# Folding the hi/lo value sums into the output projection: per-head scaling on the scalar engine, a two-head transpose and an accumulating projection with row-duplicated output weights

A Trainium2 kernel in raw Bass, reviewed for correctness before it was run.

## The reference

~~~python
import numpy as np
import jax
import jax.numpy as jnp
def _softmax(x, axis=-1):
    return jax.nn.softmax(x, axis=axis)
def _gelu(x):
    return jax.nn.gelu(x, approximate=True)
def _silu(x):
    return jax.nn.silu(x)
def _sigmoid(x):
    return jax.nn.sigmoid(x)
def _layernorm(x, axis=-1, eps=1e-05):
    m = jnp.mean(x, axis=axis, keepdims=True)
    v = jnp.var(x, axis=axis, keepdims=True)
    return (x - m) / jnp.sqrt(v + eps)
def _scatter_add(tgt, idx, src, axis=0):
    return tgt.at[idx].add(src)
def _segment_sum(src, seg, n):
    return jax.ops.segment_sum(src, seg, n)
kernel_name = 'mk_adj_resnorm_d1_adj_r2_b04e58'
def setup_inputs(seed: int=0):
    np.random.seed(seed)
    _w = jnp.asarray
    def _rec_inputs():
        import jax
        import jax.numpy as jnp
        _gk = jax.random.key(seed)
        x = -0.0005207 + 1.001 * jax.random.normal(jax.random.fold_in(_gk, 1), (4096, 128), jnp.float32)
        _a = jax.random.bernoulli(jax.random.fold_in(_gk, 2), 0.000976562, (4096, 4096))
        _a = jnp.logical_or(_a, jnp.swapaxes(_a, -1, -2))
        _a = jnp.logical_or(_a, jnp.eye(4096, dtype=bool))
        adj = _a.astype(jnp.int32)
        return (x, adj)
    x, adj = _rec_inputs()
    def _L0_gnn_setup():
        import jax, jax.numpy as jnp
        import numpy as np
        SIZE_U = 2048
        SIZE_V = 2048
        N = SIZE_U + SIZE_V
        D_IN = 128
        QK_DIM = 128
        V_DIM = 128
        HEADS = 2
        DH = QK_DIM // HEADS
        DV = V_DIM // HEADS
        SCALE = DH ** (-0.5)
        NEG_INF = -9000000000000000.0
        key = jax.random.key(seed)
        ks = jax.random.split(key, 8)
        s = 1.0 / np.sqrt(D_IN)
        x = jax.random.normal(ks[0], (N, D_IN), jnp.float32)
        adj = jax.random.randint(ks[1], (N, N), 0, 2, jnp.int32)
        Wq = jax.random.normal(ks[2], (D_IN, QK_DIM), jnp.float32) * s
        Wk = jax.random.normal(ks[3], (D_IN, QK_DIM), jnp.float32) * s
        Wv = jax.random.normal(ks[4], (D_IN, V_DIM), jnp.float32) * s
        weightr = jax.random.normal(ks[5], (V_DIM, V_DIM), jnp.float32) * s
        weightd = jax.random.normal(ks[6], (V_DIM, V_DIM), jnp.float32) * s
        bias = jnp.zeros((V_DIM,), jnp.float32)
        return {'x': x, 'adj': adj, 'Wq': Wq, 'Wk': Wk, 'Wv': Wv, 'weightr': weightr, 'weightd': weightd, 'bias': bias}
    _L0_gnn_all = _L0_gnn_setup()
    _L0_gnn_in = {k: v for k, v in _L0_gnn_all.items() if k in ('Wq', 'Wk', 'Wv', 'weightr', 'weightd', 'bias')}
    del _L0_gnn_all
    return {'x': x, 'adj': adj, 'L0_gnn_Wq': _L0_gnn_in['Wq'], 'L0_gnn_Wk': _L0_gnn_in['Wk'], 'L0_gnn_Wv': _L0_gnn_in['Wv'], 'L0_gnn_weightr': _L0_gnn_in['weightr'], 'L0_gnn_weightd': _L0_gnn_in['weightd'], 'L0_gnn_bias': _L0_gnn_in['bias']}
def reference(x, adj, L0_gnn_Wq, L0_gnn_Wk, L0_gnn_Wv, L0_gnn_weightr, L0_gnn_weightd, L0_gnn_bias):
    import jax
    import jax.numpy as jnp
    def _L0_gnn_ref(x, adj, Wq, Wk, Wv, weightr, weightd, bias):
        import jax, jax.numpy as jnp
        import numpy as np
        SIZE_U = 2048
        SIZE_V = 2048
        N = SIZE_U + SIZE_V
        D_IN = 128
        QK_DIM = 128
        V_DIM = 128
        HEADS = 2
        DH = QK_DIM // HEADS
        DV = V_DIM // HEADS
        SCALE = DH ** (-0.5)
        NEG_INF = -9000000000000000.0
        q = (x @ Wq).reshape(N, HEADS, DH)
        k = (x @ Wk).reshape(N, HEADS, DH)
        v = (x @ Wv).reshape(N, HEADS, DV)
        scores = jnp.einsum('nhd,mhd->hnm', q * SCALE, k)
        scores = jnp.where(adj[None, :, :] > 0, scores, NEG_INF)
        attn = jax.nn.softmax(scores, axis=-1)
        sat = jnp.einsum('hnm,mhd->nhd', attn, v).reshape(N, V_DIM)
        out = jnp.concatenate([sat[:SIZE_U] @ weightr, sat[SIZE_U:] @ weightd], axis=0)
        out = out + bias
        return jax.nn.leaky_relu(out, negative_slope=0.01)
    x = _layernorm(x + _L0_gnn_ref(x, adj, L0_gnn_Wq, L0_gnn_Wk, L0_gnn_Wv, L0_gnn_weightr, L0_gnn_weightd, L0_gnn_bias), axis=-1)
    return x
_drawn_inputs = setup_inputs
def setup_inputs(seed=0):
    import zlib
    import numpy as np
    out = dict(_drawn_inputs(seed))
    spreads = {'L0_gnn_bias': (0.0, 0.1)}
    factors = {}
    for name, (base, spread) in spreads.items():
        noise = np.random.default_rng([zlib.crc32(name.encode()), seed]).standard_normal(out[name].shape)
        drawn = base * np.exp(spread * noise) if base else spread * noise
        out[name] = jnp.asarray(drawn.astype(out[name].dtype))
    for name, factor in factors.items():
        out[name] = (out[name] * factor).astype(out[name].dtype)
    return out
~~~

## The kernel before

This version passed the check below.

~~~python
from contextlib import ExitStack
import concourse.bass as bass
from concourse import mybir
ALU = mybir.AluOpType
ACT = mybir.ActivationFunctionType
AX = mybir.AxisListType
F32 = mybir.dt.float32
F16 = mybir.dt.float16
BF16 = mybir.dt.bfloat16
I32 = mybir.dt.int32
P = 128
CHUNK = 512
BLOCKS = CHUNK // P
HEADS = 2
DH = 64
SCALE = DH ** -0.5
SLOPE = 0.01
EPS = 1e-5
MASKED = -(2.0 ** 100)
LIMIT = 2.0 ** 14
LIFT = 10.0
STEP = 2
WARM_BANKS = 6
def gnn_layer(nc, x, adj, wq, wk, wv, weightr, weightd, bias, out):
    N, D = x.shape
    TILES = N // P
    PAIRS = TILES // 2
    CH = N // CHUNK
    STEPS = CH // STEP
    WIDTH = STEP * CHUNK
    PAIR_STEPS = 4 * STEPS
    AHEAD = 2 * CH
    TURN_AHEAD = 2
    assert D == P and HEADS * DH == P and STEPS == 4
    x_tiles = x.rearrange("(t p) d -> p t d", p=P)
    adj_tiles = adj.rearrange("(t p) m -> p t m", p=P)
    out_tiles = out.rearrange("(t p) d -> p t d", p=P)
    X_LOADS = 4
    with ExitStack() as ctx:
        def sb(name, shape, dt):
            return ctx.enter_context(nc.sbuf_tensor(name, shape, dt))
        def sem(name):
            return ctx.enter_context(nc.semaphore(name))
        x_rows = sb("x_rows", [P, TILES, P], F32)
        x_cols = sb("x_cols", [P, N], F32)
        w_in = sb("w_in", [P, 3, P], F32)
        w_q_twice = sb("w_q_twice", [P, HEADS, 2, DH], F32)
        w_out = sb("w_out", [P, 2, P], F32)
        bias_rows = sb("bias_rows", [P, P], F32)
        ident = sb("ident", [P, P], F32)
        q_hi = sb("q_hi", [P, HEADS, N], F16)
        q_lo = sb("q_lo", [P, HEADS, N], F16)
        k_split = sb("k_split", [P, HEADS, N], F16)
        v_split = sb("v_split", [P, TILES, HEADS, 2, DH], F16)
        adj_in = sb("adj_in", [P, 2, N], I32)
        mask = sb("mask", [P, 2, N], BF16)
        rows = sb("rows", [P, HEADS, N], F32)
        p_hi = sb("p_hi", [P, 4, WIDTH], F16)
        p_lo = sb("p_lo", [P, 4, WIDTH], F16)
        k_hi_stage = p_hi[:, :, :].rearrange("p s c -> p (s c)")
        k_lo_stage = p_lo[:, :, :].rearrange("p s c -> p (s c)")
        q_stage = x_cols[:, :].bitcast(F16).rearrange("p (c s k) -> p c s k", s=2, k=CHUNK)
        maxes = sb("maxes", [P, HEADS, CH], F32)
        top = sb("top", [P, HEADS], F32)
        shift = sb("shift", [P, HEADS], F32)
        sums = sb("sums", [P, 2, HEADS, STEPS], F32)
        total = sb("total", [P, 2, HEADS], F32)
        inverse = sb("inverse", [P, 2, HEADS], F32)
        side = sb("side", [P, HEADS, DH], F32)
        sat = sb("sat", [P, HEADS * DH], F32)
        sat_cols = sb("sat_cols", [P, P], F32)
        projected_sat = sb("projected_sat", [P, P], F32)
        linear = sb("linear", [P, P], F32)
        active = sb("active", [P, P], F32)
        resid = sb("resid", [P, 2, P], F32)
        stats = sb("stats", [P, 6], F32)
        moments = sb("moments", [P, 2, 2], F32)
        rstd = sb("rstd", [P, 2], F32)
        offset = sb("offset", [P, 2], F32)
        power = sb("power", [P, 1], F32)
        normed = sb("normed", [P, 2, P], F32)
        peaks = sb("peaks", [P, 8], F32)
        peaks_all = sb("peaks_all", [P, 8], F32)
        x_peak = sb("x_peak", [P, 1], F32)
        bounds = sb("bounds", [P, 3], F32)
        pow2 = sb("pow2", [P, 3], F32)
        recip2 = sb("recip2", [P, 3], F32)
        factors = sb("factors", [P, 3], F32)
        qk_pow2 = sb("qk_pow2", [P, 1], F32)
        exp_scale = sb("exp_scale", [P, 1], F32)
        neg_scale = sb("neg_scale", [P, 1], F32)
        v_back = sb("v_back", [P, 1], F32)
        ps = ctx.enter_context(nc.psum_tensor("ps", [P, 8, CHUNK], F32))
        SCORE, TURN, SAT = 0, 2, 6
        SIDE_T, SIDE_P = P, 2 * P
        x_loaded = [sem(f"x_loaded{i}") for i in range(X_LOADS)]
        weights_loaded = sem("weights_loaded")
        twice_loaded = sem("twice_loaded")
        ends_loaded = sem("ends_loaded")
        adj_loaded = [sem(f"adj_loaded{i}") for i in range(2)]
        ident_ready = sem("ident_ready")
        power_ready = sem("power_ready")
        peaks_ready = sem("peaks_ready")
        peaks_shared = sem("peaks_shared")
        w_out_ready = sem("w_out_ready")
        setup = sem("setup")
        x_turned = sem("x_turned")
        x_taken = sem("x_taken")
        projected = sem("projected")
        hi_split = sem("hi_split")
        lo_split = sem("lo_split")
        k_placed = [sem(f"k_placed{i}") for i in range(STEPS)]
        k_placed_second = sem("k_placed_second")
        q_placed = sem("q_placed")
        masked = sem("masked")
        scored = sem("scored")
        scores_taken = sem("scores_taken")
        tops_ready = sem("tops_ready")
        shifts_ready = sem("shifts_ready")
        probs_ready = sem("probs_ready")
        turned = sem("turned")
        hi_ready = sem("hi_ready")
        lo_ready = sem("lo_ready")
        attended = sem("attended")
        totals_ready = sem("totals_ready")
        inverse_ready = sem("inverse_ready")
        side_ready = sem("side_ready")
        merged = sem("merged")
        sat_turned = sem("sat_turned")
        sat_ready = sem("sat_ready")
        sat_projected = sem("sat_projected")
        projection_ready = sem("projection_ready")
        linear_ready = sem("linear_ready")
        active_ready = sem("active_ready")
        resid_ready = sem("resid_ready")
        stats_ready = sem("stats_ready")
        moments_ready = sem("moments_ready")
        rstd_ready = sem("rstd_ready")
        offset_ready = sem("offset_ready")
        normed_ready = sem("normed_ready")
        stored = [sem(f"stored{i}") for i in range(2)]
        SETUP_STEPS = 10
        carrier = {name: sem(f"carrier_{name}") for name in ("DVE", "Pool")}
        def wait(eng, s, value):
            if not isinstance(value, int) or value > 0:
                eng.wait_ge(s, value)
        jobs = [("q first", 0, 0, 1)] + [("k", None, c, STEP) for c in range(0, CH, STEP)]
        early = len(jobs)
        jobs += [("q first", 1, 0, 1)] + [("v", None, c, STEP) for c in range(0, CH, STEP)]
        jobs += [("q", None, 1, STEP - 1)] + [("q", None, c, STEP) for c in range(STEP, CH, STEP)]
        groups = [[("score", STEP * i + j) for j in range(STEP)] for i in range(AHEAD // STEP)]
        late = [("job", n) for n in range(early, len(jobs))]
        assert len(late) == len(groups) + 1
        warm = [("job", n) for n in range(early)]
        warm_pe = warm + groups[0] + late[:1]
        for i, group in enumerate(groups):
            warm = warm + group + late[i:i + 1]
            if i > 0:
                warm_pe = warm_pe + late[i:i + 1] + group
        warm, warm_pe = warm + late[-1:], warm_pe + late[-1:]
        def wait_apart(eng, s, value):
            eng.wait_ge(s, value)
            if not isinstance(value, int):
                eng.sem_inc(carrier[eng.engine.name], 1)
        def turned_probs(s):
            bank = TURN + STEP * (s % 2)
            return ps[:, bank:bank + STEP, :].rearrange("p b c -> p (b c)")
        def bank_of(n):
            return 2 + (2 * n + CH) % WARM_BANKS
        def projection(n, chunks):
            return ps[:, bank_of(n):bank_of(n) + chunks, :].rearrange("p b c -> p (b c)")
        x_flat = x_rows[:, :, :].rearrange("p t d -> p (t d)")
        block = ctx.enter_context(nc.Block())
        @block.sync
        def _(sp):
            def load_adj(t, q, par):
                wait(sp, masked, STEPS * (t - 1) if not isinstance(t, int) or t >= 2 else 0)
                sp.dma_start(adj_in[:, par, :], adj_tiles[:, t, :]).then_inc(adj_loaded[par], 16)
            def store(t, par):
                sp.wait_ge(normed_ready, t + 1)
                sp.dma_start(out_tiles[:, t, :], normed[:, par, :]).then_inc(stored[par], 16)
            per = TILES // X_LOADS
            for i in range(X_LOADS):
                sp.dma_start(x_rows[:, i * per:(i + 1) * per, :], x_tiles[:, i * per:(i + 1) * per, :])\
                  .then_inc(x_loaded[i], 16)
            for i, w in enumerate((wq, wk, wv)):
                sp.dma_start(w_in[:, i, :], w).then_inc(weights_loaded, 16)
            for r in range(2):
                sp.dma_start(w_q_twice[:, :, r, :], wq.rearrange("i (h d) -> i h d", h=HEADS)).then_inc(twice_loaded, 16)
            load_adj(0, 0, 0)
            sp.dma_start(w_out[:, 0, :], weightr).then_inc(ends_loaded, 16)
            sp.dma_start(w_out[:, 1, :], weightd).then_inc(ends_loaded, 16)
            sp.dma_start(bias_rows[:, :], bias.partition_broadcast(P)).then_inc(ends_loaded, 16)
            LAG = 5
            for c in range(0, CH, STEP):
                cols = slice(c * CHUNK, (c + STEP) * CHUNK)
                for half, (ready, stage) in enumerate(((hi_split, k_hi_stage), (lo_split, k_lo_stage))):
                    sp.wait_ge(ready, jobs.index(("k", None, c, STEP)) + 1)
                    sp.dma_start(k_split[half * DH:(half + 1) * DH, 0, cols], stage[0:DH, cols])\
                      .then_inc(k_placed[c // STEP], 16)
            for half, stage in enumerate((k_hi_stage, k_lo_stage)):
                sp.dma_start(k_split[half * DH:(half + 1) * DH, 1, :], stage[DH:P, :]).then_inc(k_placed_second, 16)
            load_adj(1, 0, 1)
            load_adj(2, 1, 0)
            for part, (ready, q_part) in enumerate(((hi_split, q_hi), (lo_split, q_lo))):
                sp.wait_ge(ready, len(jobs))
                for half in range(2):
                    for h in range(HEADS):
                        sp.dma_start(q_part[half * DH:(half + 1) * DH, h, CHUNK:].rearrange("p (c k) -> p c k", k=CHUNK),
                                     q_stage[h * DH:(h + 1) * DH, 1:, part, :]).then_inc(q_placed, 16)
            for t in range(3, 6):
                load_adj(t, t // 2, t % 2)
                if t >= LAG:
                    store(t - LAG, (t - LAG) % 2)
            with sp.Fori(3, PAIRS) as q:
                for r in range(2):
                    load_adj(2 * q + r, q, r)
                    store(2 * q + r - LAG, (r - LAG) % 2)
            for t in range(TILES - LAG, TILES):
                store(t, t % 2)
            sp.wait_ge(stored[0], 16 * PAIRS)
            sp.wait_ge(stored[1], 16 * PAIRS)
        @block.gpsimd
        def _(pool):
            nc.gpsimd.memset(ident[:, :], 0.0).then_inc(ident_ready, 1)
            pool.wait_ge(ident_ready, 1)
            nc.gpsimd.affine_select(out=ident[:, :], in_=ident[:, :], compare_op=ALU.not_equal, fill=1.0,
                                    base=0, pattern=[[-1, P]], channel_multiplier=1).then_inc(ident_ready, 1)
            nc.gpsimd.memset(power[:, :], -0.5).then_inc(power_ready, 1)
            pool.wait_ge(peaks_ready, X_LOADS + 2)
            nc.gpsimd.partition_all_reduce(peaks_all[:, :], peaks[:, :], P, bass.bass_isa.ReduceOp.max)\
              .then_inc(peaks_shared, 1)
            def make_mask(t, q, par, part):
                if part == 0:
                    if not isinstance(t, int) or t >= 2:
                        wait_apart(pool, scores_taken, 2 * CH * (t - 1))
                    wait_apart(pool, adj_loaded[par], 16 * (q + 1))
                c = slice(part * WIDTH, (part + 1) * WIDTH)
                nc.gpsimd.tensor_scalar(mask[:, par, c], adj_in[:, par, c], 0.0, MASKED, ALU.is_le, ALU.mult)\
                  .then_inc(masked, 1)
            def add_bias(t):
                pool.wait_ge(projection_ready, t + 1)
                wait(pool, active_ready, t)
                nc.gpsimd.tensor_tensor(linear[:, :], projected_sat[:, :], bias_rows[:, :], ALU.add)\
                  .then_inc(linear_ready, 1)
            def add_x(t, par):
                pool.wait_ge(active_ready, t + 1)
                nc.gpsimd.tensor_tensor(resid[:, par, :], active[:, :], x_flat[:, bass.ds(t * P, P)], ALU.add)\
                  .then_inc(resid_ready, 1)
            def inverse_deviation(t, par):
                pool.wait_ge(moments_ready, 2 * t + 2)
                nc.gpsimd.tensor_tensor(rstd[:, par:par + 1], moments[:, par, 1:2], power[:, :], ALU.pow)\
                  .then_inc(rstd_ready, 1)
            def mask_pair(q):
                for r in range(2):
                    t = 2 * q + r
                    first = isinstance(t, int) and t < 4
                    if isinstance(t, int) and t == 0:
                        pool.wait_ge(masked, STEPS)
                        continue
                    for part in range(STEPS):
                        make_mask(t, q, r, part)
                        if part == 1 and not (first and t < 3):
                            add_bias(t - 3)
                        if part == 2 and not first:
                            inverse_deviation(t - 4, r)
                        if part == 3 and not (first and t < 3):
                            add_x(t - 3, 1 - r)
            pool.wait_ge(power_ready, 1)
            pool.wait_ge(ends_loaded, 16 * 3)
            mask_pair(0)
            mask_pair(1)
            with pool.Fori(2, PAIRS) as q:
                mask_pair(q)
            for t in range(TILES, TILES + 4):
                if t < TILES + 3:
                    add_bias(t - 3)
                inverse_deviation(t - 4, t % 2)
                if t < TILES + 3:
                    add_x(t - 3, (t - 3) % 2)
        @block.scalar
        def _(act):
            def shift_of(unit, h):
                act.wait_ge(tops_ready, unit + 1)
                nc.scalar.activation(shift[:, h:h + 1], top[:, h:h + 1], ACT.Copy, bias=LIFT, scale=neg_scale[:, :])\
                  .then_inc(shifts_ready, 1)
            def exps(unit, h, tile_par, part):
                if part == 0:
                    act.wait_ge(shifts_ready, unit + 1)
                c = slice(part * WIDTH, (part + 1) * WIDTH)
                nc.scalar.activation(rows[:, h, c], rows[:, h, c], ACT.Exp, bias=shift[:, h:h + 1],
                                     scale=exp_scale[:, :], accum_out=sums[:, tile_par, h, part:part + 1])\
                  .then_inc(probs_ready, 1)
            def upper_part(n, s):
                act.wait_ge(turned, n + 1)
                wait(act, attended, n - 3)
                nc.scalar.copy(p_hi[:, s % 4, :], turned_probs(s)).then_inc(hi_ready, 1)
            def side_of(unit, h, tile, par):
                act.wait_ge(attended, STEPS * (unit + 1))
                act.wait_ge(inverse_ready, tile + 1)
                nc.scalar.mul(side[:, h, :], ps[:, SAT + h, DH:2 * DH], inverse[:, par, h:h + 1]).then_inc(side_ready, 1)
            def normalise(tile, pairs_before, par):
                act.wait_ge(offset_ready, tile + 1)
                wait(act, stored[par], 16 * pairs_before)
                nc.scalar.activation(normed[:, par, :], resid[:, par, :], ACT.Identity, bias=offset[:, par:par + 1],
                                     scale=rstd[:, par:par + 1]).then_inc(normed_ready, 1)
            def projection_copy(tile):
                act.wait_ge(sat_projected, tile + 1)
                wait(act, linear_ready, tile)
                nc.scalar.copy(projected_sat[:, :], ps[:, SAT + 1, SIDE_P:SIDE_P + P]).then_inc(projection_ready, 1)
            def sat_copy(tile):
                act.wait_ge(sat_turned, tile + 1)
                nc.scalar.copy(sat_cols[:, :], ps[:, SAT + 1, SIDE_T:SIDE_T + P]).then_inc(sat_ready, 1)
            for n in range(CH):
                act.wait_ge(x_turned, n + 1)
                nc.scalar.copy(x_cols[:, n * CHUNK:(n + 1) * CHUNK], ps[:, 2 + n % WARM_BANKS, :]).then_inc(x_taken, 1)
            act.wait_ge(setup, SETUP_STEPS)
            exp_at = {CH + 2 + 2 * k: k for k in range(STEPS - 1)}
            for kind, n in warm:
                if kind == "job":
                    what, h, c, chunks = jobs[n]
                    act.wait_ge(projected, n + 1)
                    src = projection(n, chunks)
                    cols = slice(c * CHUNK, (c + chunks) * CHUNK)
                    if what == "q first":
                        nc.scalar.mul(q_hi[:, h, cols], src, factors[:, 0:1]).then_inc(hi_split, 1)
                    elif what == "k":
                        nc.scalar.mul(k_hi_stage[:, cols], src, factors[:, 1:2]).then_inc(hi_split, 1)
                    elif what == "q":
                        nc.scalar.mul(q_stage[:, c:c + chunks, 0, :], src.rearrange("p (c k) -> p c k", k=CHUNK),
                                      factors[:, 0:1]).then_inc(hi_split, 1)
                    else:
                        dst = v_split[:, c * BLOCKS:(c + chunks) * BLOCKS, :, 0, :].rearrange("p t h d -> p (t h) d")
                        nc.scalar.mul(dst, src.rearrange("p (a d) -> p a d", d=DH), factors[:, 2:3]).then_inc(hi_split, 1)
                elif n == CH + 1:
                    shift_of(0, 0)
                elif n in exp_at:
                    exps(0, 0, 0, exp_at[n])
            exps(0, 0, 0, STEPS - 1)
            act.wait_ge(k_placed_second, 16 * 2)
            for n in range(TURN_AHEAD):
                upper_part(n, n)
            def pair(p, first, last):
                for s in range(PAIR_STEPS):
                    k, i = divmod(s, STEPS)
                    h, r = k % 2, k // 2
                    n, unit, tile = p * PAIR_STEPS + s, 4 * p + k, 2 * p + r
                    ahead = s + TURN_AHEAD
                    if h == 0 and not (first and k == 0):
                        if i == 2:
                            sat_copy(tile - 1)
                        if i == 3:
                            projection_copy(tile - 1)
                    if i == 0 and ahead < PAIR_STEPS:
                        upper_part(n + TURN_AHEAD, ahead)
                    if h == 0 and i == 0 and not (first and k == 0):
                        side_of(unit - 1, 1, tile - 1, 1 - r)
                    if h == 1 and i == 1:
                        side_of(unit - 1, 0, tile, r)
                    if not (last and k == 3):
                        if i == 0:
                            shift_of(unit + 1, 1 - h)
                        exps(unit + 1, 1 - h, (k + 1) // 2 % 2, i)
                    if i > 0 and not (last and ahead >= PAIR_STEPS):
                        upper_part(n + TURN_AHEAD, ahead)
                    if h == 1 and i == 3 and not (first and r < 2):
                        normalise(tile - 2, p - 1, r)
            pair(0, True, False)
            pair(1, False, False)
            with act.Fori(2, PAIRS - 1) as p:
                pair(p, False, False)
            pair(PAIRS - 1, False, True)
            side_of(2 * TILES - 1, 1, TILES - 1, 1)
            sat_copy(TILES - 1)
            projection_copy(TILES - 1)
            normalise(TILES - 2, PAIRS - 1, 0)
            normalise(TILES - 1, PAIRS - 1, 1)
        @block.vector
        def _(dve):
            def mask_max(g, h, tile, tile_par, j, slot, before):
                if h == 0 and j % STEP == 0:
                    dve.wait_ge(masked, STEPS * tile + j // STEP + 1)
                wait(dve, turned, before + 1)
                wait_apart(dve, scored, g + 1)
                c = slice(j * CHUNK, (j + 1) * CHUNK)
                nc.vector.tensor_tensor_reduce(out=rows[:, h, c], in0=ps[:, SCORE + slot, :], in1=mask[:, tile_par, c],
                                               scale=1.0, scalar=2 * MASKED, op0=ALU.add, op1=ALU.max,
                                               accum_out=maxes[:, h, j:j + 1]).then_inc(scores_taken, 1)
            def top_of(unit, h):
                dve.wait_ge(scores_taken, CH * (unit + 1))
                nc.vector.tensor_reduce(top[:, h:h + 1], maxes[:, h, :], AX.X, ALU.max).then_inc(tops_ready, 1)
            def lower_part(n, s):
                dve.wait_ge(hi_ready, n + 1)
                nc.vector.tensor_tensor(p_lo[:, s % 4, :], turned_probs(s), p_hi[:, s % 4, :], ALU.subtract)\
                  .then_inc(lo_ready, 1)
            def sum_up(unit, tile, par):
                dve.wait_ge(probs_ready, STEPS * (unit + 1))
                nc.vector.tensor_reduce(total[:, par, :], sums[:, par, :, :], AX.X, ALU.add).then_inc(totals_ready, 1)
            def invert_sums(tile, par):
                dve.wait_ge(totals_ready, tile + 1)
                nc.vector.reciprocal(inverse[:, par, :], total[:, par, :]).then_inc(inverse_ready, 1)
            def merge(unit, h, tile, par):
                dve.wait_ge(side_ready, unit + 1)
                if h == 0:
                    wait(dve, sat_turned, tile)
                nc.vector.scalar_tensor_tensor(out=sat[:, h * DH:(h + 1) * DH], in0=ps[:, SAT + h, 0:DH],
                                               scalar=inverse[:, par, h:h + 1], in1=side[:, h, :],
                                               op0=ALU.mult, op1=ALU.add).then_inc(merged, 1)
            def leaky(tile):
                dve.wait_ge(linear_ready, tile + 1)
                wait(dve, resid_ready, tile)
                nc.vector.scalar_tensor_tensor(out=active[:, :], in0=linear[:, :], scalar=SLOPE, in1=linear[:, :],
                                               op0=ALU.mult, op1=ALU.max).then_inc(active_ready, 1)
            def statistics(tile, par):
                wait_apart(dve, resid_ready, tile + 1)
                nc.vector.bn_stats(stats[:, :], resid[:, par, :]).then_inc(stats_ready, 1)
            def mean_variance(tile, par):
                wait_apart(dve, stats_ready, tile + 1)
                nc.vector.bn_aggr(moments[:, par, :], stats[:, :]).then_inc(moments_ready, 1)
            def add_eps(tile, par):
                dve.wait_ge(moments_ready, 2 * tile + 1)
                nc.vector.tensor_scalar(moments[:, par, 1:2], moments[:, par, 1:2], EPS, None, ALU.add)\
                  .then_inc(moments_ready, 1)
            def offset_of(tile, par):
                dve.wait_ge(rstd_ready, tile + 1)
                nc.vector.scalar_tensor_tensor(out=offset[:, par:par + 1], in0=moments[:, par, 0:1], scalar=-1.0,
                                               in1=rstd[:, par:par + 1], op0=ALU.mult, op1=ALU.mult)\
                  .then_inc(offset_ready, 1)
            nc.vector.memset(peaks[:, 7:8], 0.0).then_inc(peaks_ready, 1)
            per = TILES // X_LOADS * P
            for i in range(X_LOADS):
                dve.wait_ge(x_loaded[i], 16)
                nc.vector.tensor_reduce(peaks[:, i:i + 1], x_flat[:, i * per:(i + 1) * per], AX.X, ALU.max,
                                        apply_absolute_value=True).then_inc(peaks_ready, 1)
            dve.wait_ge(weights_loaded, 16 * 3)
            nc.vector.tensor_reduce(peaks[:, 4:7], w_in[:, :, :], AX.X, ALU.max, apply_absolute_value=True)\
              .then_inc(peaks_ready, 1)
            dve.wait_ge(peaks_shared, 1)
            nc.vector.tensor_reduce(x_peak[:, :], peaks_all[:, 0:X_LOADS], AX.X, ALU.max).then_inc(setup, 1)
            dve.wait_ge(setup, 1)
            nc.vector.tensor_scalar(bounds[:, :], peaks_all[:, 4:7], x_peak[:, :], float(D), ALU.mult, ALU.mult)\
              .then_inc(setup, 1)
            dve.wait_ge(setup, 2)
            nc.vector.tensor_scalar(recip2[:, :], bounds[:, :], 2.0 ** -60, None, ALU.max).then_inc(setup, 1)
            dve.wait_ge(setup, 3)
            nc.vector.tensor_scalar(pow2[:, :].bitcast(I32), recip2[:, :].bitcast(I32), 0x7F800000, None,
                                    ALU.bitwise_and).then_inc(setup, 1)
            dve.wait_ge(setup, 4)
            nc.vector.reciprocal(recip2[:, :], pow2[:, :]).then_inc(setup, 1)
            dve.wait_ge(setup, 5)
            nc.vector.tensor_scalar(factors[:, :], recip2[:, :], LIMIT, None, ALU.mult).then_inc(setup, 1)
            nc.vector.tensor_tensor(qk_pow2[:, :], pow2[:, 0:1], pow2[:, 1:2], ALU.mult).then_inc(setup, 1)
            dve.wait_ge(setup, 7)
            nc.vector.tensor_scalar(exp_scale[:, :], qk_pow2[:, :], SCALE / LIMIT ** 2, None, ALU.mult).then_inc(setup, 1)
            nc.vector.tensor_scalar(neg_scale[:, :], qk_pow2[:, :], -SCALE / LIMIT ** 2, None, ALU.mult)\
              .then_inc(setup, 1)
            nc.vector.tensor_scalar(v_back[:, :], pow2[:, 2:3], 1.0 / LIMIT, None, ALU.mult).then_inc(setup, 1)
            for kind, n in warm:
                if kind == "job":
                    what, h, c, chunks = jobs[n]
                    dve.wait_ge(hi_split, n + 1)
                    src = projection(n, chunks)
                    cols = slice(c * CHUNK, (c + chunks) * CHUNK)
                    if what == "v":
                        src = src.rearrange("p (a d) -> p a d", d=DH)
                        v = v_split[:, c * BLOCKS:(c + chunks) * BLOCKS, :, :, :].rearrange("p t h s d -> p (t h) s d")
                        hi, lo, factor = v[:, :, 0, :], v[:, :, 1, :], factors[:, 2:3]
                    elif what == "k":
                        hi, lo, factor = k_hi_stage[:, cols], k_lo_stage[:, cols], factors[:, 1:2]
                    elif what == "q":
                        src = src.rearrange("p (c k) -> p c k", k=CHUNK)
                        parts = q_stage[:, c:c + chunks, :, :]
                        hi, lo, factor = parts[:, :, 0, :], parts[:, :, 1, :], factors[:, 0:1]
                    else:
                        hi, lo, factor = q_hi[:, h, cols], q_lo[:, h, cols], factors[:, 0:1]
                    nc.vector.scalar_tensor_tensor(out=lo, in0=src, scalar=factor, in1=hi, op0=ALU.mult,
                                                   op1=ALU.subtract).then_inc(lo_split, 1)
                    for part in {2: (0, 1), 3: (2,), 4: (3,)}.get(n, ()):
                        dve.wait_ge(adj_loaded[0], 16)
                        c = slice(part * WIDTH, (part + 1) * WIDTH)
                        nc.vector.tensor_scalar(mask[:, 0, c], adj_in[:, 0, c], 0.0, MASKED, ALU.is_le, ALU.mult)\
                          .then_inc(masked, 1)
                else:
                    h, j = divmod(n, CH)
                    mask_max(n, h, 0, 0, j, n % 2, -1)
                    if n == CH:
                        top_of(0, 0)
                        dve.wait_ge(setup, SETUP_STEPS)
                        dve.wait_ge(ends_loaded, 16 * 3)
                        nc.vector.tensor_scalar(w_out[:, :, :], w_out[:, :, :], v_back[:, :], None, ALU.mult)\
                          .then_inc(w_out_ready, 1)
            lower_part(0, 0)
            def pair(p, first, last):
                for s in range(PAIR_STEPS):
                    k, i = divmod(s, STEPS)
                    h, r = k % 2, k // 2
                    n, unit, tile = p * PAIR_STEPS + s, 4 * p + k, 2 * p + r
                    if not (last and k >= 2):
                        mask_max(STEP * n + AHEAD, h, tile + 1, 1 - r, STEP * i, 0, n)
                    if i == 0 and not (last and k == 3):
                        top_of(unit + 1, 1 - h)
                    if i == 0 and h == 1:
                        sum_up(unit, tile, r)
                    if not (last and s + 1 >= PAIR_STEPS):
                        lower_part(n + 1, s + 1)
                    if i == 0 and h == 1:
                        invert_sums(tile, r)
                    if not (last and k >= 2):
                        mask_max(STEP * n + AHEAD + 1, h, tile + 1, 1 - r, STEP * i + 1, 1, n)
                    if h == 0 and i == 0 and not (first and k == 0):
                        merge(unit - 1, 1, tile - 1, 1 - r)
                    if h == 1 and i == 1:
                        merge(unit - 1, 0, tile, r)
                    if h == 1 and i == 2 and not (first and r == 0):
                        leaky(tile - 1)
                    if not first:
                        if h == 0 and i == 1:
                            statistics(tile - 2, r)
                        if h == 0 and i == 2:
                            mean_variance(tile - 2, r)
                        if h == 0 and i == 3:
                            add_eps(tile - 2, r)
                        if h == 1 and i == 2:
                            offset_of(tile - 2, r)
            pair(0, True, False)
            with dve.Fori(1, PAIRS - 1) as p:
                pair(p, False, False)
            pair(PAIRS - 1, False, True)
            merge(2 * TILES - 1, 1, TILES - 1, 1)
            for t in (TILES - 2, TILES - 1):
                if t == TILES - 1:
                    leaky(t)
                statistics(t, t % 2)
                mean_variance(t, t % 2)
                add_eps(t, t % 2)
                offset_of(t, t % 2)
        @block.tensor
        def _(pe):
            def score(g, h, tile, j, slot):
                wait(pe, scores_taken, g - 1)
                tile_cols, c = bass.ds(tile * P, P), slice(j * CHUNK, (j + 1) * CHUNK)
                nc.tensor.matmul(ps[:, SCORE + slot, :], q_hi[:, h, tile_cols], k_split[:, h, c], start=True, stop=False)
                nc.tensor.matmul(ps[:, SCORE + slot, :], q_lo[:, h, tile_cols], k_split[:, h, c], start=False, stop=True)\
                  .then_inc(scored, 1)
            def turn(n, s, unit, h):
                i = s % STEPS
                pe.wait_ge(probs_ready, STEPS * unit + i + 1)
                wait(pe, lo_ready, n - 1)
                for b in range(STEP * BLOCKS):
                    c = slice(i * WIDTH + b * P, i * WIDTH + (b + 1) * P)
                    last = nc.tensor.transpose(turned_probs(s)[:, b * P:(b + 1) * P], rows[:, h, c], ident[:, :])
                last.then_inc(turned, 1)
            def attend(n, s, unit, tile, h, half):
                i = s % STEPS
                if half == 0:
                    pe.wait_ge(lo_ready, n + 1)
                if half == 0 and i == 0:
                    wait(pe, merged, unit - 1)
                    if h == 1:
                        wait(pe, projection_ready, tile)
                for b in range(half * BLOCKS, (half + 1) * BLOCKS):
                    c = slice(b * P, (b + 1) * P)
                    v = v_split[:, i * STEP * BLOCKS + b, h, :, :].rearrange("p s d -> p (s d)")
                    nc.tensor.matmul(ps[:, SAT + h, 0:2 * DH], p_hi[:, s % 4, c], v,
                                     start=(i == 0 and b == 0), stop=False, skip_group_check=True)
                    last = nc.tensor.matmul(ps[:, SAT + h, 0:DH], p_lo[:, s % 4, c], v[:, 0:DH], start=False,
                                            stop=(i == STEPS - 1 and b == STEP * BLOCKS - 1), skip_group_check=True)
                if half == STEP - 1:
                    last.then_inc(attended, 1)
            def turn_sat(tile):
                pe.wait_ge(merged, 2 * tile + 2)
                nc.tensor.transpose(ps[:, SAT + 1, SIDE_T:SIDE_T + P], sat[:, :], ident[:, :]).then_inc(sat_turned, 1)
            def project_sat(tile):
                pe.wait_ge(sat_ready, tile + 1)
                w = w_out[:, :, :].rearrange("p s d -> p (s d)")[:, bass.ds(tile // (TILES // 2) * P, P)]
                nc.tensor.matmul(ps[:, SAT + 1, SIDE_P:SIDE_P + P], sat_cols[:, :], w, start=True, stop=True)\
                  .then_inc(sat_projected, 1)
            pe.wait_ge(ident_ready, 2)
            for n in range(CH):
                if n % 2 == 0:
                    pe.wait_ge(x_loaded[n // 2], 16)
                wait(pe, x_taken, n - WARM_BANKS + 1)
                for b in range(BLOCKS):
                    last = nc.tensor.transpose(ps[:, 2 + n % WARM_BANKS, b * P:(b + 1) * P],
                                               x_rows[:, n * BLOCKS + b, :], ident[:, :])
                last.then_inc(x_turned, 1)
            pe.wait_ge(weights_loaded, 16 * 3)
            pe.wait_ge(twice_loaded, 16 * 2)
            for kind, n in warm_pe:
                if kind == "score":
                    h, j = divmod(n, CH)
                    if j == 0:
                        pe.wait_ge(lo_split, early + 1 if h == 1 else 1)
                    if h == 0 and j % STEP == 0:
                        pe.wait_ge(k_placed[j // STEP], 16 * 2)
                    if h == 1 and j == 0:
                        pe.wait_ge(k_placed_second, 16 * 2)
                    score(n, h, 0, j, n % 2)
                    continue
                what, h, c, chunks = jobs[n]
                if n < WARM_BANKS // 2:
                    pe.wait_ge(x_taken, min(2 * n + CH - WARM_BANKS + STEP, CH))
                else:
                    pe.wait_ge(lo_split, n - WARM_BANKS // 2 + 1)
                target = projection(n, chunks)
                if what == "v":
                    for b in range(chunks * BLOCKS):
                        keys = slice(c * CHUNK + b * P, c * CHUNK + (b + 1) * P)
                        last = nc.tensor.matmul(target[:, b * P:(b + 1) * P], x_cols[:, keys], w_in[:, 2, :],
                                                start=True, stop=True)
                else:
                    if what == "q first":
                        w = w_q_twice[:, h, :, :].rearrange("p r d -> p (r d)")
                    else:
                        w = w_in[:, 0 if what == "q" else 1, :]
                    for b in range(chunks):
                        last = nc.tensor.matmul(target[:, b * CHUNK:(b + 1) * CHUNK], w,
                                                x_cols[:, (c + b) * CHUNK:(c + b + 1) * CHUNK], start=True, stop=True)
                last.then_inc(projected, 1)
            for n in range(TURN_AHEAD):
                pe.wait_ge(lo_split, max(m for m in range(len(jobs)) if bank_of(m) == TURN + STEP * n) + 1)
                turn(n, n, 0, 0)
            pe.wait_ge(lo_split, len(jobs))
            def pair(p, last):
                for s in range(PAIR_STEPS):
                    k, i = divmod(s, STEPS)
                    h, r = k % 2, k // 2
                    n, unit, tile = p * PAIR_STEPS + s, 4 * p + k, 2 * p + r
                    if not (last and k >= 2):
                        score(STEP * n + AHEAD, h, tile + 1, STEP * i, 0)
                    if not (last and s + TURN_AHEAD >= PAIR_STEPS):
                        ahead = s + TURN_AHEAD
                        turn(n + TURN_AHEAD, ahead, 4 * p + ahead // STEPS, ahead // STEPS % 2)
                    attend(n, s, unit, tile, h, 0)
                    if not (last and k >= 2):
                        score(STEP * n + AHEAD + 1, h, tile + 1, STEP * i + 1, 1)
                    attend(n, s, unit, tile, h, 1)
                    if h == 0 and not (isinstance(p, int) and p == 0 and k == 0):
                        if i == 1:
                            turn_sat(tile - 1)
                        if i == 2:
                            project_sat(tile - 1)
            pe.wait_ge(w_out_ready, 1)
            pair(0, False)
            pe.wait_ge(q_placed, 16 * 4 * HEADS)
            with pe.Fori(1, PAIRS - 1) as p:
                pair(p, False)
            pair(PAIRS - 1, True)
            turn_sat(TILES - 1)
            project_sat(TILES - 1)
_INS = ["x", "adj", "L0_gnn_Wq", "L0_gnn_Wk", "L0_gnn_Wv", "L0_gnn_weightr", "L0_gnn_weightd", "L0_gnn_bias"]
def kernel(**inputs):
    import numpy as _np
    import concourse.bacc as _bacc
    from concourse import mybir as _mybir
    from concourse.bass_utils import run_bass_kernel_spmd as _run
    nc = _bacc.Bacc("TRN2", target_bir_lowering=False, num_devices=1)
    arrays, args = {}, []
    for name in _INS:
        a = _np.ascontiguousarray(inputs[name])
        arrays[f"in_{name}_dram"] = a
        args.append(nc.dram_tensor(f"in_{name}_dram", a.shape, _mybir.dt.from_np(a.dtype), kind="ExternalInput").ap())
    shape = inputs["x"].shape
    args.append(nc.dram_tensor("out_0_dram", shape, _mybir.dt.float32, kind="ExternalOutput").ap())
    gnn_layer(nc, *args)
    r = _run(nc, [arrays], core_ids=[0])
    return r.results[0]["out_0_dram"]
~~~

## The change

The two partial sums of each head, from the high and low parts of V, were scaled, the low one on the scalar engine and the high one on the vector engine, and added on the vector engine before the transpose and the output projection. This version scales both halves with one scalar instruction, keeps them side by side in `sat`, and lets the projection matmul add them: each head gets its own transpose and matmul, with output weight rows stored twice along the partitions. The vector engine loses its merge work and one semaphore disappears. The output weight and bias loads also move behind the K placement, so that they no longer sit ahead of the K DMAs.

~~~diff
--- before.py
+++ after.py
@@ -44,9 +44,9 @@
         x_rows = sb("x_rows", [P, TILES, P], F32)
         x_cols = sb("x_cols", [P, N], F32)
         w_in = sb("w_in", [P, 3, P], F32)
         w_q_twice = sb("w_q_twice", [P, HEADS, 2, DH], F32)
-        w_out = sb("w_out", [P, 2, P], F32)
+        w_out = sb("w_out", [P, 2, HEADS, P], F32)
         bias_rows = sb("bias_rows", [P, P], F32)
         ident = sb("ident", [P, P], F32)
         q_hi = sb("q_hi", [P, HEADS, N], F16)
         q_lo = sb("q_lo", [P, HEADS, N], F16)
@@ -65,11 +65,10 @@
         shift = sb("shift", [P, HEADS], F32)
         sums = sb("sums", [P, 2, HEADS, STEPS], F32)
         total = sb("total", [P, 2, HEADS], F32)
         inverse = sb("inverse", [P, 2, HEADS], F32)
-        side = sb("side", [P, HEADS, DH], F32)
-        sat = sb("sat", [P, HEADS * DH], F32)
-        sat_cols = sb("sat_cols", [P, P], F32)
+        sat = sb("sat", [P, HEADS, 2 * DH], F32)
+        sat_cols = sb("sat_cols", [P, HEADS, P], F32)
         projected_sat = sb("projected_sat", [P, P], F32)
         linear = sb("linear", [P, P], F32)
         active = sb("active", [P, P], F32)
         resid = sb("resid", [P, 2, P], F32)
@@ -91,9 +90,9 @@
         neg_scale = sb("neg_scale", [P, 1], F32)
         v_back = sb("v_back", [P, 1], F32)
         ps = ctx.enter_context(nc.psum_tensor("ps", [P, 8, CHUNK], F32))
         SCORE, TURN, SAT = 0, 2, 6
-        SIDE_T, SIDE_P = P, 2 * P
+        SIDE_T, SIDE_P = P, (1 + HEADS) * P
         x_loaded = [sem(f"x_loaded{i}") for i in range(X_LOADS)]
         weights_loaded = sem("weights_loaded")
         twice_loaded = sem("twice_loaded")
         ends_loaded = sem("ends_loaded")
@@ -123,10 +122,9 @@
         lo_ready = sem("lo_ready")
         attended = sem("attended")
         totals_ready = sem("totals_ready")
         inverse_ready = sem("inverse_ready")
-        side_ready = sem("side_ready")
-        merged = sem("merged")
+        scaled = sem("scaled")
         sat_turned = sem("sat_turned")
         sat_ready = sem("sat_ready")
         sat_projected = sem("sat_projected")
         projection_ready = sem("projection_ready")
@@ -187,11 +185,8 @@
                 sp.dma_start(w_in[:, i, :], w).then_inc(weights_loaded, 16)
             for r in range(2):
                 sp.dma_start(w_q_twice[:, :, r, :], wq.rearrange("i (h d) -> i h d", h=HEADS)).then_inc(twice_loaded, 16)
             load_adj(0, 0, 0)
-            sp.dma_start(w_out[:, 0, :], weightr).then_inc(ends_loaded, 16)
-            sp.dma_start(w_out[:, 1, :], weightd).then_inc(ends_loaded, 16)
-            sp.dma_start(bias_rows[:, :], bias.partition_broadcast(P)).then_inc(ends_loaded, 16)
             LAG = 5
             for c in range(0, CH, STEP):
                 cols = slice(c * CHUNK, (c + STEP) * CHUNK)
                 for half, (ready, stage) in enumerate(((hi_split, k_hi_stage), (lo_split, k_lo_stage))):
@@ -200,8 +195,13 @@
                       .then_inc(k_placed[c // STEP], 16)
             for half, stage in enumerate((k_hi_stage, k_lo_stage)):
                 sp.dma_start(k_split[half * DH:(half + 1) * DH, 1, :], stage[DH:P, :]).then_inc(k_placed_second, 16)
             load_adj(1, 0, 1)
+            for i, w in enumerate((weightr, weightd)):
+                for r in range(2):
+                    sp.dma_start(w_out[r * DH:(r + 1) * DH, i, :, :], w.rearrange("(h d) c -> d h c", h=HEADS))\
+                      .then_inc(ends_loaded, 16)
+            sp.dma_start(bias_rows[:, :], bias.partition_broadcast(P)).then_inc(ends_loaded, 16)
             load_adj(2, 1, 0)
             for part, (ready, q_part) in enumerate(((hi_split, q_hi), (lo_split, q_lo))):
                 sp.wait_ge(ready, len(jobs))
                 for half in range(2):
@@ -266,9 +266,9 @@
                             inverse_deviation(t - 4, r)
                         if part == 3 and not (first and t < 3):
                             add_x(t - 3, 1 - r)
             pool.wait_ge(power_ready, 1)
-            pool.wait_ge(ends_loaded, 16 * 3)
+            pool.wait_ge(ends_loaded, 16 * 5)
             mask_pair(0)
             mask_pair(1)
             with pool.Fori(2, PAIRS) as q:
                 mask_pair(q)
@@ -294,12 +294,13 @@
             def upper_part(n, s):
                 act.wait_ge(turned, n + 1)
                 wait(act, attended, n - 3)
                 nc.scalar.copy(p_hi[:, s % 4, :], turned_probs(s)).then_inc(hi_ready, 1)
-            def side_of(unit, h, tile, par):
+            def scale_sum(unit, h, tile, par):
                 act.wait_ge(attended, STEPS * (unit + 1))
                 act.wait_ge(inverse_ready, tile + 1)
-                nc.scalar.mul(side[:, h, :], ps[:, SAT + h, DH:2 * DH], inverse[:, par, h:h + 1]).then_inc(side_ready, 1)
+                wait(act, sat_turned, tile)
+                nc.scalar.mul(sat[:, h, :], ps[:, SAT + h, 0:2 * DH], inverse[:, par, h:h + 1]).then_inc(scaled, 1)
             def normalise(tile, pairs_before, par):
                 act.wait_ge(offset_ready, tile + 1)
                 wait(act, stored[par], 16 * pairs_before)
                 nc.scalar.activation(normed[:, par, :], resid[:, par, :], ACT.Identity, bias=offset[:, par:par + 1],
@@ -309,9 +310,9 @@
                 wait(act, linear_ready, tile)
                 nc.scalar.copy(projected_sat[:, :], ps[:, SAT + 1, SIDE_P:SIDE_P + P]).then_inc(projection_ready, 1)
             def sat_copy(tile):
                 act.wait_ge(sat_turned, tile + 1)
-                nc.scalar.copy(sat_cols[:, :], ps[:, SAT + 1, SIDE_T:SIDE_T + P]).then_inc(sat_ready, 1)
+                nc.scalar.copy(sat_cols[:, :, :].rearrange("p h q -> p (h q)"), ps[:, SAT + 1, SIDE_T:SIDE_P]).then_inc(sat_ready, 1)
             for n in range(CH):
                 act.wait_ge(x_turned, n + 1)
                 nc.scalar.copy(x_cols[:, n * CHUNK:(n + 1) * CHUNK], ps[:, 2 + n % WARM_BANKS, :]).then_inc(x_taken, 1)
             act.wait_ge(setup, SETUP_STEPS)
@@ -353,11 +354,11 @@
                             projection_copy(tile - 1)
                     if i == 0 and ahead < PAIR_STEPS:
                         upper_part(n + TURN_AHEAD, ahead)
                     if h == 0 and i == 0 and not (first and k == 0):
-                        side_of(unit - 1, 1, tile - 1, 1 - r)
+                        scale_sum(unit - 1, 1, tile - 1, 1 - r)
                     if h == 1 and i == 1:
-                        side_of(unit - 1, 0, tile, r)
+                        scale_sum(unit - 1, 0, tile, r)
                     if not (last and k == 3):
                         if i == 0:
                             shift_of(unit + 1, 1 - h)
                         exps(unit + 1, 1 - h, (k + 1) // 2 % 2, i)
@@ -369,9 +370,9 @@
             pair(1, False, False)
             with act.Fori(2, PAIRS - 1) as p:
                 pair(p, False, False)
             pair(PAIRS - 1, False, True)
-            side_of(2 * TILES - 1, 1, TILES - 1, 1)
+            scale_sum(2 * TILES - 1, 1, TILES - 1, 1)
             sat_copy(TILES - 1)
             projection_copy(TILES - 1)
             normalise(TILES - 2, PAIRS - 1, 0)
             normalise(TILES - 1, PAIRS - 1, 1)
@@ -398,15 +399,8 @@
                 nc.vector.tensor_reduce(total[:, par, :], sums[:, par, :, :], AX.X, ALU.add).then_inc(totals_ready, 1)
             def invert_sums(tile, par):
                 dve.wait_ge(totals_ready, tile + 1)
                 nc.vector.reciprocal(inverse[:, par, :], total[:, par, :]).then_inc(inverse_ready, 1)
-            def merge(unit, h, tile, par):
-                dve.wait_ge(side_ready, unit + 1)
-                if h == 0:
-                    wait(dve, sat_turned, tile)
-                nc.vector.scalar_tensor_tensor(out=sat[:, h * DH:(h + 1) * DH], in0=ps[:, SAT + h, 0:DH],
-                                               scalar=inverse[:, par, h:h + 1], in1=side[:, h, :],
-                                               op0=ALU.mult, op1=ALU.add).then_inc(merged, 1)
             def leaky(tile):
                 dve.wait_ge(linear_ready, tile + 1)
                 wait(dve, resid_ready, tile)
                 nc.vector.scalar_tensor_tensor(out=active[:, :], in0=linear[:, :], scalar=SLOPE, in1=linear[:, :],
@@ -485,10 +479,10 @@
                     mask_max(n, h, 0, 0, j, n % 2, -1)
                     if n == CH:
                         top_of(0, 0)
                         dve.wait_ge(setup, SETUP_STEPS)
-                        dve.wait_ge(ends_loaded, 16 * 3)
-                        nc.vector.tensor_scalar(w_out[:, :, :], w_out[:, :, :], v_back[:, :], None, ALU.mult)\
+                        dve.wait_ge(ends_loaded, 16 * 5)
+                        nc.vector.tensor_scalar(w_out[:, :, :, :], w_out[:, :, :, :], v_back[:, :], None, ALU.mult)\
                           .then_inc(w_out_ready, 1)
             lower_part(0, 0)
             def pair(p, first, last):
                 for s in range(PAIR_STEPS):
@@ -506,12 +500,8 @@
                     if i == 0 and h == 1:
                         invert_sums(tile, r)
                     if not (last and k >= 2):
                         mask_max(STEP * n + AHEAD + 1, h, tile + 1, 1 - r, STEP * i + 1, 1, n)
-                    if h == 0 and i == 0 and not (first and k == 0):
-                        merge(unit - 1, 1, tile - 1, 1 - r)
-                    if h == 1 and i == 1:
-                        merge(unit - 1, 0, tile, r)
                     if h == 1 and i == 2 and not (first and r == 0):
                         leaky(tile - 1)
                     if not first:
                         if h == 0 and i == 1:
@@ -525,9 +515,8 @@
             pair(0, True, False)
             with dve.Fori(1, PAIRS - 1) as p:
                 pair(p, False, False)
             pair(PAIRS - 1, False, True)
-            merge(2 * TILES - 1, 1, TILES - 1, 1)
             for t in (TILES - 2, TILES - 1):
                 if t == TILES - 1:
                     leaky(t)
                 statistics(t, t % 2)
@@ -554,9 +543,9 @@
                 i = s % STEPS
                 if half == 0:
                     pe.wait_ge(lo_ready, n + 1)
                 if half == 0 and i == 0:
-                    wait(pe, merged, unit - 1)
+                    wait(pe, scaled, unit - 1)
                     if h == 1:
                         wait(pe, projection_ready, tile)
                 for b in range(half * BLOCKS, (half + 1) * BLOCKS):
                     c = slice(b * P, (b + 1) * P)
@@ -567,15 +556,20 @@
                                             stop=(i == STEPS - 1 and b == STEP * BLOCKS - 1), skip_group_check=True)
                 if half == STEP - 1:
                     last.then_inc(attended, 1)
             def turn_sat(tile):
-                pe.wait_ge(merged, 2 * tile + 2)
-                nc.tensor.transpose(ps[:, SAT + 1, SIDE_T:SIDE_T + P], sat[:, :], ident[:, :]).then_inc(sat_turned, 1)
+                pe.wait_ge(scaled, 2 * tile + 2)
+                for h in range(HEADS):
+                    last = nc.tensor.transpose(ps[:, SAT + 1, SIDE_T + h * P:SIDE_T + (h + 1) * P], sat[:, h, :], ident[:, :])
+                last.then_inc(sat_turned, 1)
             def project_sat(tile):
                 pe.wait_ge(sat_ready, tile + 1)
-                w = w_out[:, :, :].rearrange("p s d -> p (s d)")[:, bass.ds(tile // (TILES // 2) * P, P)]
-                nc.tensor.matmul(ps[:, SAT + 1, SIDE_P:SIDE_P + P], sat_cols[:, :], w, start=True, stop=True)\
-                  .then_inc(sat_projected, 1)
+                side = tile // (TILES // 2)
+                for h in range(HEADS):
+                    w = w_out[:, :, :, :].rearrange("p s h d -> p (s h d)")[:, bass.ds((side * HEADS + h) * P, P)]
+                    last = nc.tensor.matmul(ps[:, SAT + 1, SIDE_P:SIDE_P + P], sat_cols[:, h, :], w,
+                                            start=(h == 0), stop=(h == HEADS - 1))
+                last.then_inc(sat_projected, 1)
             pe.wait_ge(ident_ready, 2)
             for n in range(CH):
                 if n % 2 == 0:
                     pe.wait_ge(x_loaded[n // 2], 16)
~~~

## The check

The check is the build for the chip, then a run in the instruction-level simulator with its race detector on. The run must end, and the outputs must be finite and agree with the reference within bounds. The ways it can end:

A. it passes
B. a data race: two accesses to the same memory (SBUF, PSUM or DRAM) that nothing orders, a PSUM bank conflict among them
C. a semaphore race: a wait that different increments can meet, or an increment or clear that is not ordered with a wait and can change what the wait sees
D. deadlock or hang: instructions wait on each other for ever, whether the build finds the cycle, the simulator stops, or the run times out
E. NaN or inf turns up in an output or on the way
F. wrong values: finite, but they differ from the reference by more than the check allows
G. a read of memory that was never written or still holds another tile's data, or an access out of bounds
H. the build refuses the kernel: no space, an operand or instruction that the hardware rules do not allow, or a check of the builder such as low-precision accumulation
I. the chip stops the program with an error

## The review, before the run

**Algebra and layout.** `v_split` is `[.., h, s, d]`, so columns 0:DH of bank `SAT + h` hold (p_hi+p_lo)·v_hi and DH:2DH hold p_hi·v_lo. `scale_sum` covers `0:2 * DH`, all written by the p_hi matmul.
- After the transpose, partition r·64+d of `sat_cols[:, h, :]` is half r, feature d.
- The DMA puts `w[h*64+d, c]` at `w_out[r*DH+d, i, h, c]`. Both halves therefore meet the same weight row, and the two-head accumulation gives sat @ w.
- The flat offset `(side * HEADS + h) * P` peaks at 384, plus 128 makes 512, the full row. `side` is `tile // 16`, matching the 2048-row split.

**Loads.** Four `w_out` DMAs plus the bias give 80, and both waiters use `16 * 5`. The four regions are disjoint and cover the tile. Only dim 0 of the SBUF destination steps partitions.

**Moved loads and deadlock.** The loads now follow waits for `hi_split` and `lo_split` up to 5.
- Those need `setup`, which needs `peaks_shared`. Pool runs `partition_all_reduce` before its `ends_loaded` wait.
- DVE waits at `n == CH`, after jobs 0 to 4. `load_adj(1, 0, 1)` has no wait. There is no cycle.

**`scaled`.** ACT increments it in unit order: head 0 at slot 2t+1, i=1, and head 1 at slot 2t+2, i=0. The total is 64.
- `wait(pe, scaled, unit - 1)` protects the bank last used by unit−2.
- `turn_sat` waits for `2 * tile + 2`; the last wait is 64.
- ACT's wait for `attended` covers only the previous unit, which PE finishes without later ACT work. The last wait is 256, against 256 attend steps.

**`sat` reuse.** ACT overwrites it after `wait(act, sat_turned, tile)`. The increment sits on the second transpose, and PE finishes in order.

**`sat_cols` reuse.** `sat_copy(tile)` waits for `turn_sat(tile)`, which follows `project_sat(tile-1)` on PE.

**`inverse` reuse, the least certain place.** DVE used to wait on `side_ready` directly. Now `invert_sums(tile)` must not overwrite the parity slot that `scale_sum` of tile−2 reads.
- `sum_up` waits for `probs_ready` at 4·(2·tile+2). ACT issues those exps in slot 2·tile.
- The last read for tile−2 is in slot 2·tile−2, earlier in ACT order. The wait implies it is done.
- The old kernel already used such an order: `normalise` reads `resid`, and a later `projection_copy` leads to Pool's rewrite.

**Other orderings that merge might have supplied.** `top`, `sums`, `offset`, `moments`, `rstd` and `p_lo` are each ordered through `turned`, `inverse_ready`, the `projection_ready` chain or `hi_ready`. None needs merge.

**PSUM bank 7.** Columns 0:128 hold attention, 128:384 the transposes, 384:512 the projection; that is exactly 512.
- The Trainium skill's PSUM page says a first matmul clears written bits over the whole bank. Transposes and projection run in head-0 slots, and for the last tile after the last slot, when head 1's group is complete.
- The next head-1 group waits for `projection_ready`.
- The second projection matmul, `start=(h == 0)` false, directly follows the first and adds onto it.
- ACT's reads and PE's writes of the bank alternate through `attended`, `scaled`, `sat_turned`, `sat_ready`, `sat_projected` and `projection_ready`.

**Build.** SBUF grows by 1.5 KiB to about 203 KiB plus under 1 KiB of small tensors, below the roughly 208 KiB the skill's SBUF page gives.
- No use of `side_ready`, `merged` or the `side` tensor remains.
- `scale_sum` carries three register-valued waits. PE's `attend` already does so.
- `w_out` in `tensor_scalar` has three contiguous free dims.

**Numerics.** The same fp32 terms are scaled before being added. Nothing unwritten is read.

A 88%, B 4%, C 1%, D 2%, E 0.5%, F 1.5%, G 0.5%, H 2.3%, I 0.2%

Forecast: A

## The result

The version passed the check.

## Why

The check passed. The kernel before it passed too, so the new ordering is what needs explaining. No run with a part left out is shown, so the points below rest on the code.

**The algebra.** Each head's bank holds the high-part sum in columns 0:64 and the low-part sum in 64:128. `scale_sum` reads `0:2 * DH` and scales both by the same `inverse`. After the transpose they lie on partitions 0–63 and 64–127 of `sat_cols[:, h, :]`. The load into `w_out[r * DH:(r + 1) * DH, i, :, :]` puts the same weight rows under both halves, so the contraction adds them, as merge did. Loading only `r = 0` would have left half of the tile unwritten.

**Accumulation in bank 7.** The two projection matmuls use `start=(h == 0)` and run back to back. On a chip, with `start=True` on both, the second would have overwritten the first and only head 1 would have reached the output. By the Trainium skill's PSUM page, a first matmul clears the written bits of the whole bank in the 32-partition quadrants it writes, here all four. That does no harm here: `turn_sat` waits for `scaled` at `2 * tile + 2`, so head 1's sums are finished and read. The next head-1 group waits for `projection_ready`. Columns 0:128, 128:384 and 384:512 do not overlap.

**`sat`, `sat_cols` and the sum banks.** ACT rewrites `sat` only after `wait(act, sat_turned, tile)`, and that increment sits on the second transpose. With it on the first, `sat_copy` could have read the second transpose's columns before they were written. `sat_copy` of a tile waits for that tile's transposes, which follow the previous projection on PE. `wait(pe, scaled, unit - 1)` frees a sum bank after ACT has read it; ACT is now the only reader of the sums.

**`inverse`.** DVE no longer waits directly on the readers of `inverse`. `invert_sums` of tile t follows `sum_up`, which waits for `probs_ready` at 4·(2t+2). ACT issues those exponentials in slot 2t. Its last read of that parity slot, for tile t−2, is in slot 2t−2, earlier on the same engine. With a single `inverse` slot, the reader would have been tile t−1's head 1, in slot 2t at i = 0. The exponential that completes the count is issued at i = 3 of that slot, so the order would still have held, with much less distance.

**The moved loads.** On SP they come after waits for at most 5 splits and before `sp.wait_ge(ready, len(jobs))`, which is 14. On DVE the wait for `ends_loaded` at score 8 comes when 9 splits are done. Had the loads been placed after SP's wait for 14, DVE would have waited for loads that SP had not issued, while SP waited for splits DVE had not reached. Both waiters ask for 80, the total of five DMAs; keeping 48 would have let DVE or Pool read data still in flight.

**Space.** The tiles come to about 203 KiB per partition plus under 1 KiB of small ones, 1.5 KiB more than before.

The pass does not settle which of these waits has slack, how close the values lie to the bounds, or whether the kernel became faster. The slips named here are not run.

## On a chip

The pass leaves open the speed, since ACT now does all the scaling, and the exact fp32 rounding of the projection; no chip run is shown. By the skill's PSUM page, a mistake in the written bits gives wrong numbers without an error on a chip, so a comparison of values there would still be worth having. That the bits are used correctly here rests on the code and this simulator pass.

## The review in hindsight

The forecast was right. The step that decided it was asking what the removed merge had ordered besides its own sum. The review named `inverse` as the least certain place and closed it with numbers: `probs_ready` at 4·(2·tile+2) comes from slot 2·tile, and the last reader sits in slot 2·tile−2 on the same engine.

The other deciding step was bank 7: `start=(h == 0)` was read together with the whole-bank clearing of written bits, and head 1's group was shown to be complete before the transposes.

One closure is thin. The review clears `top`, `sums`, `offset`, `moments`, `rstd` and `p_lo` in a single sentence that names several semaphores without pairing them. For `top` the chain can be written out: the old shift precedes that unit's exponentials on ACT, PE's turn waits for `probs_ready`, and DVE's `mask_max` waits for `turned`. The claim holds there, but a reader must rebuild each chain. The deadlock part was correct, though it did not compare the new place of the loads with SP's wait for 14, the nearest place where they would have hung.

## What to carry to other kernels

When a step is removed from one engine, list every buffer whose reuse its waits protected, and find for each the remaining chain with its count. When a sum moves into PSUM accumulation, check the start flag of every matmul and what else is live in that bank, because the first matmul clears the written bits of the whole bank in the 32-partition quadrants it writes. When DMAs move in an issue queue, compare the waits before their new place with the progress of the engines that need them, and recount the total wherever the number of DMAs on a semaphore changes.
